# A change to a kernel

A Trainium2 kernel in Tile for eight cores. Each change is traced through the code before it is run; then its result is given, and at the end why.

## The inputs

From the reference program:

~~~python
kernel_name = 'mk_adj_preln_d1_adj_r2_a017d9'
_drawn_inputs = setup_float32
def setup_float32(seed: int=0):
    np.random.seed(seed)
    _w = jnp.asarray
    def _rec_inputs():
        import jax
        import jax.numpy as jnp
        _gk = jax.random.key(0)
        x = -0.0002928 + 1 * jax.random.normal(jax.random.fold_in(_gk, 1), (8192, 256), jnp.float32)
        _w = (1.0 + jnp.arange(8192, dtype=jnp.float32)) ** (-0.5)
        _w = _w / _w.mean()
        _pij = jnp.clip(0.000244141 * _w[:, None] * _w[None, :], 0.0, 1.0)
        _a = jax.random.uniform(jax.random.fold_in(_gk, 2), (8192, 8192)) < _pij
        _a = jnp.logical_or(_a, jnp.eye(8192, dtype=bool))
        _af = _a.astype(jnp.float32)
        _af = _af * jax.random.uniform(jax.random.fold_in(_gk, 3), (8192, 8192), jnp.float32, 0.05, 1)
        adj = _af
        return (x, adj)
    x, adj = _rec_inputs()
    def _L0_gnn_setup():
        import jax, jax.numpy as jnp
        import numpy as np
        EPS = 1e-08
        key = jax.random.key(0)
        k1, k2, k3, k4 = jax.random.split(key, 4)
        N, IN, OUT = (4096, 256, 256)
        x = jax.random.normal(k1, (N, IN), dtype=jnp.float32)
        adj = jax.random.uniform(k2, (N, N), dtype=jnp.float32)
        W = jax.random.normal(k3, (OUT, IN), dtype=jnp.float32) * (1.0 / np.sqrt(IN))
        b = jax.random.normal(k4, (OUT,), dtype=jnp.float32) * 0.01
        return {'x': x, 'adj': adj, 'W': W, 'b': b}
    _L0_gnn_all = _L0_gnn_setup()
    _L0_gnn_in = {k: v for k, v in _L0_gnn_all.items() if k in ('W', 'b')}
    del _L0_gnn_all
    return {'x': x, 'adj': adj, 'L0_gnn_W': _L0_gnn_in['W'], 'L0_gnn_b': _L0_gnn_in['b']}
def setup_float32(seed=0):
    import zlib
    import numpy as np
    out = dict(_drawn_inputs(seed))
    spreads = {}
    factors = {'L0_gnn_b': 7.393}
    for name, (base, spread) in spreads.items():
        noise = np.random.default_rng([zlib.crc32(name.encode()), seed]).standard_normal(out[name].shape)
        drawn = base * np.exp(spread * noise) if base else spread * noise
        out[name] = jnp.asarray(drawn.astype(out[name].dtype))
    for name, factor in factors.items():
        out[name] = (out[name] * factor).astype(out[name].dtype)
    return out
def setup_inputs():
    return {k: jnp.asarray(v).astype(jnp.bfloat16) for k, v in setup_float32(0).items()}
~~~

## The kernel

This version passes the check below.

~~~python
from concourse import mybir
import concourse.bass as bass
from concourse.masks import make_identity
from concourse.libnrt import ArmIdentity, PhysicalAddress
from concourse.replica_groups import get_dma_mask_from_physical
BF = mybir.dt.bfloat16
F32 = mybir.dt.float32
AF = mybir.ActivationFunctionType
ALU = mybir.AluOpType
ENG = mybir.EngineType
D = 256
NK = 8
NU = 16
GROUP = [list(range(8))]
ARMS = 128
PROMPT = (5, 6, 7, 8, 9)
NPE = 5
STEPS = [(u, None) for u in range(5)] + [(5, 0), (5, 1), (6, None), (7, 0), (7, 1), (8, 0), (9, 0), (8, 1), (9, 1),
                                         (10, None), (11, 0), (11, 1), (12, None), (13, 0), (13, 1), (14, None),
                                         (15, 0), (15, 1)]
FINAL = {u: s for s, (u, A) in enumerate(STEPS)}
PLACE = [(0, 0), (1, 0), (2, 0), (0, 0), (1, 0), (2, 0), (2, 1), (0, 0), (1, 0), (1, 1), (2, 0), (0, 0), (2, 1), (0, 1),
         (1, 0), (2, 0), (2, 1), (0, 0), (1, 0), (1, 1), (2, 0), (0, 0), (0, 1)]
DEFER = {4: 0, 6: 0}
SLOT = [0, 1, 2, 3, 4, 5, 6, 7, 8, 9, 10, 10, 11, 11, 11, 11]
PREP = {0: 0.9, 1: 0.6, 2: 0.3, 3: 0.6, 4: 0.3, 5: 0.6}
def input_shard_spec():
    rows = (("core_a", "core_b", "hbm"), None)
    return {"adj": rows, "x": rows}
def plan():
    load = [5.6, 9.2, 13.4, 17.3, 21.2, 23.5, 25.0, 28.9, 31.0, 32.7, 35.0, 36.9, 39.2, 41.5, 45.3, 47.5, 49.3, 53.0,
            54.9, 57.0, 60.8, 63.1, 64.7]
    t_z = [load[FINAL[u]] + (5.6 if u < NPE else 5.0 if u in PROMPT else 8.0) for u in range(NU)]
    t_z = [max(t_z[v] for v in range(NU) if SLOT[v] == SLOT[u]) for u in range(NU)]
    t_tr = {}
    for s, (u, A) in enumerate(STEPS):
        for half in range(2) if A is None else [A]:
            t_tr[u // 2, half] = load[s] + (2.8 if u < 2 else 1.7 if A == 0 else 2.3 if u < NPE else 3.5 if A is None else 3.5)
    events = [(load[FINAL[u]] + 0.95, 1.2, ("sum", u)) for u in range(NPE)]
    events += [(load[FINAL[u]] + 2.2, c, ("prep", u)) for u, c in PREP.items()]
    events.sort()
    todo = {m: list(range(NU)) for m in range(NK)}
    begun = set()
    items = [[] for _ in STEPS]
    t, s, c = 5.5, 0, 0.526
    while any(todo.values()):
        while s + 1 < len(STEPS) and load[s + 1] - 1.0 <= t and not any(e[2][1] <= STEPS[s][0] and FINAL[e[2][1]] <= s for e in events):
            s += 1
        if events and events[0][0] <= t + 0.5 * c:
            t0, cost, item = events.pop(0)
            items[s].append(item)
            t = max(t, t0) + cost
            continue
        best = None
        for m in range(NK):
            if not todo[m] or (m % 2 and m - 1 not in begun):
                continue
            u = todo[m][0]
            if t_tr[m, u // 8] > t or t_z[u] > t:
                continue
            left = len(todo[m]) if t < t_z[NU - 1] else 1000 - (m // 2 + 4 * (m % 2))
            if best is None or left > best[0]:
                best = (left, m, u)
        if best is None:
            if 0 < s <= FINAL[11]:
                items[s].append(None)
            t += 0.16
            continue
        _, m, u = best
        todo[m].pop(0)
        begun.add(m)
        items[s].append((m, u))
        t += c
    return items
def kernel(tc, ins, outs):
    nc = tc.nc
    adj, x, W, bvec = ins["adj"], ins["x"], ins["L0_gnn_W"], ins["L0_gnn_b"]
    out = outs[0]
    items = plan()
    pid = nc.sync.partition_id()
    phys = {ArmIdentity(k, n=ARMS).logical: k for k in range(ARMS)}
    with tc.sbuf_pool(name="res", bufs=1) as res, \
         tc.sbuf_pool(name="junkp", bufs=1) as junkp, \
         tc.sbuf_pool(name="work", bufs=2) as work, \
         tc.psum_pool(name="accp", bufs=1) as accp, \
         tc.psum_pool(name="psp", bufs=1) as psp, \
         tc.manual_schedule(engines={ENG.PE, ENG.DVE, ENG.Activation, ENG.SP, ENG.Pool}):
        prep_pool = tc.sbuf_pool(name="prep", bufs=1)
        prep = prep_pool.__enter__()
        adjT = [res.tile([128, 32, 128], F32, name=f"adjT{k}") for k in range(NK)]
        adjB = [t[:].bitcast(BF).rearrange("p b (i t) -> p b i t", t=2) for t in adjT]
        zr = [res.tile([128, 2, 2, D], BF, name=f"zr{u}") for u in range(NU)]
        natb = [res.tile([128, 2, 2048], BF, name=f"nat{i}") for i in range(3)]
        acc = [accp.tile([128, 2, D], F32, name=f"acc{m}") for m in range(4)]
        xh = [res.tile([128, 2, D], BF, name=f"x{h}") for h in range(4)]
        xs = [xh[k // 2][:, k % 2] for k in range(NK)]
        z0s = [res.tile([128, D], BF, name=f"z0_{k}") for k in range(NK)]
        dis = res.tile([128, NK], F32, name="dis")
        adj_q = adj[:, :].rearrange("i (a c) -> a i c", a=4)
        def load_step(s):
            (u, A), (j, half) = STEPS[s], PLACE[s]
            for I in range(2):
                rows = slice(64 * u + 32 * I, 64 * u + 32 * I + 32)
                if A is None:
                    for a in range(4):
                        nc.sync.dma_start(out=natb[j][32 * a:32 * a + 32, I], in_=adj[rows, 2048 * a:2048 * a + 2048])
                else:
                    for h in range(2):
                        c0, c1 = 1024 * h + 512 * A, 1024 * half + 512 * h
                        nc.sync.dma_start(out=natb[j][:, I, c1:c1 + 512], in_=adj_q[:, rows, c0:c0 + 512])
        x_v = x[:, :].rearrange("(h k p) d -> h p k d", p=128, k=2)
        w_nat = prep.tile([128, 2, D], BF, name="w_nat")
        b_bc = res.tile([128, D], BF, name="b_bc")
        nc.sync.dma_start(out=xh[0][:], in_=x_v[0])
        nc.scalar.dma_start(out=w_nat[:], in_=W[:, :].rearrange("(o p) d -> p o d", p=128))
        nc.scalar.dma_start(out=xh[1][:], in_=x_v[1])
        load_step(0)
        nc.sync.dma_start(out=xh[2][:], in_=x_v[2])
        load_step(1)
        nc.sync.dma_start(out=xh[3][:], in_=x_v[3])
        load_step(2)
        eps5 = res.tile([128, 1], F32, name="eps5")
        nc.vector.memset(eps5[:], 1e-5)
        eps8 = res.tile([128, 1], F32, name="eps8")
        nc.vector.memset(eps8[:], 1e-8)
        warm = res.tile([128, 1], F32, name="warm")
        nc.scalar.activation(warm[:], eps5[:], AF.Sqrt)
        ident = prep.tile([128, 128], BF, name="ident")
        make_identity(nc, ident[:])
        m32 = res.tile([128, 32], BF, name="m32")
        with nc.allow_low_precision(reason="zeros and ones"):
            nc.vector.tensor_reduce(m32[:], ident[:].rearrange("p (b i) -> p i b", b=4),
                                    axis=mybir.AxisListType.X, op=ALU.add)
        wT = prep.tile([128, 2, D], BF, name="wT")
        wps = psp.tile([128, 2, D], BF, name="tp")
        for ii in range(2):
            for o in range(2):
                nc.tensor.transpose(wps[:, ii, 128 * o:128 * o + 128], w_nat[:, o, 128 * ii:128 * ii + 128], ident[:])
        nc.scalar.copy(wT[:], wps[:])
        rstd = [res.tile([128, 2], F32, name=f"rstd{p}") for p in range(4)]
        mv = res.tile([128, 2, 2], F32, name="mv")
        st = res.tile([128, 2, 6], F32, name="st")
        nm = [res.tile([128, 2], F32, name=f"nm{p}") for p in range(4)]
        sv = [res.tile([128, 2], F32, name=f"sv{p}") for p in range(4)]
        ys, tps, yTs, zps = {}, {}, {}, {}
        def junk_act(n, rows=slice(0, 128)):
            return junkp.tile([128, 2048], mybir.dt.uint8, name="ja")[rows, 0:n]
        def prep_n(p, j):
            nc.scalar.activation(junk_act(D), xh[p][:, j], AF.Copy, scale=-1.0 / D, accum_out=nm[p][:, j:j + 1])
        def prep_v(p, j):
            nc.scalar.activation(junk_act(D), xh[p][:, j], AF.Square, bias=nm[p][:, j:j + 1],
                                 accum_out=sv[p][:, j:j + 1])
        def prep_q(p):
            nc.scalar.activation(rstd[p][:], sv[p][:], AF.Sqrt, bias=eps5[:], scale=1.0 / D)
        def prep_r(p):
            nc.vector.reciprocal(rstd[p][:], rstd[p][:])
        def prep_y(p, j):
            k = 2 * p + j
            ys[k] = prep.tile([128, D], BF, name="y", bufs=4)
            if p:
                nc.scalar.activation(ys[k][:], xs[k], AF.Relu, bias=nm[p][:, j:j + 1])
            else:
                nc.vector.tensor_scalar(ys[k][:], xs[k], mv[:, j, 0:1], 0.0, op0=ALU.subtract, op1=ALU.max)
        def prep_t(p):
            tp = tps[p] = psp.tile([128, 2, 2, 128], BF, name="tp")
            for j in range(2):
                for ii in range(2):
                    nc.tensor.transpose(tp[:, j, ii], ys[2 * p + j][:, 128 * ii:128 * ii + 128], ident[:])
        def prep_c(p):
            yTs[p] = prep.tile([128, 2, 2, 128], BF, name="yT")
            nc.scalar.copy(yTs[p][:], tps[p][:])
        def prep_m(p):
            zps[p] = psp.tile([128, 2, D], F32, name=f"zp{p % 2}")
            for j in range(2):
                for ii in range(2):
                    nc.tensor.matmul(zps[p][:, j], lhsT=yTs[p][:, j, ii], rhs=wT[:, ii], start=ii == 0, stop=ii == 1)
        def prep_z(k):
            nc.scalar.activation(z0s[k][:], zps[k // 2][:, k % 2], AF.Copy, scale=rstd[k // 2][:, k % 2:k % 2 + 1])
        for j in range(2):
            nc.vector.bn_stats(st[:, j], xs[j])
        for j in range(2):
            nc.vector.bn_aggr(mv[:, j], st[:, j])
        for j in range(2):
            prep_y(0, j)
        nc.scalar.activation(rstd[0][:], mv[:, :, 1], AF.Sqrt, bias=eps5[:], scale=1.0)
        prep_r(0)
        prep_t(0)
        prep_c(0)
        for j in range(2):
            prep_n(1, j)
            prep_v(1, j)
        for j in range(2):
            prep_y(1, j)
        dve_fill = {1: [(prep_r, 1)], 3: [(prep_r, 2)], 4: [(prep_r, 3)]}
        pe_fill = {0: [(prep_m, 0), (prep_t, 1)], 1: [(prep_m, 1)], 2: [(prep_t, 2)], 3: [(prep_m, 2)], 4: [(prep_t, 3)],
                   5: [(prep_m, 3)]}
        stats = {p: [(f, p, j) for f in (prep_n, prep_v) for j in range(2)] for p in range(2, 4)}
        relus = {p: [(prep_y, p, j) for j in range(2)] for p in range(2, 4)}
        act_fill = {0: [(prep_z, 1), (prep_q, 1), (prep_c, 1)], 1: stats[2] + relus[2] + [(prep_q, 2)],
                    2: [(prep_z, 2), (prep_z, 3), (prep_c, 2)] + stats[3],
                    3: relus[3] + [(prep_q, 3), (prep_z, 4), (prep_z, 5)], 4: [(prep_c, 3)], 9: [(prep_z, 6)],
                    11: [(prep_z, 7)]}
        parts = [res.tile([128, 2, 2], F32, name=f"parts{i}") for i in range(6)]
        for ps in parts:
            nc.gpsimd.memset(ps[:], 0.0)
        def run(table, u):
            for f, *args in table.get(u, []):
                f(*args)
        idle = acc[3][:, 0]
        started = [False] * NK
        def unit_product(m, u):
            bank = acc[m // 2]
            for b in range(2):
                for t in range(2):
                    st_ = (m % 2 == 0) and not started[m]
                    started[m] = True
                    nc.tensor.matmul(bank[:, m % 2], lhsT=adjB[m][:, 2 * u + b, :, t], rhs=zr[u][:, b, t],
                                     start=st_, stop=u == NU - 1 and b == 1 and t == 1, skip_group_check=True)
        gats = {}
        split = {u for u, A in STEPS if A is not None}
        def parts_of(u):
            return parts[u % 4] if u in split else parts[4 + u % 2]
        sqs = {}
        rs = psp.tile([128, D], F32, name="rs")
        deg5 = res.tile([128, 1], F32, name="deg5")
        def sum_rows(u):
            for c in range(0, 2048, D):
                for I in range(2):
                    r0 = 64 * (u % 2) + 32 * I
                    nc.tensor.matmul(rs[r0:r0 + 32], lhsT=m32[:], rhs=natb[PLACE[FINAL[u]][0]][:, I, c:c + D],
                                     start=c == 0, stop=c == 2048 - D, skip_group_check=True)
        def gather(u):
            ps = parts_of(u)
            gat = gats[u] = work.tile([32, 4, 4], F32, name="gat")
            eng = nc.vector if u in PROMPT else nc.gpsimd
            for q in range(4):
                eng.tensor_copy(gat[:, q], ps[32 * q:32 * q + 32].rearrange("p i j -> p (i j)"))
        def root(u):
            if u < NPE:
                rows = slice(64 * (u % 2), 64 * (u % 2) + 64)
                nc.scalar.activation(junk_act(D, rows), rs[rows], AF.Copy, accum_out=deg5[rows])
                sq = sqs[u] = work.tile([128, 1], F32, name="sq")
                nc.scalar.activation(sq[rows], deg5[rows], AF.Sqrt, bias=eps8[rows], scale=1.0)
            else:
                deg = work.tile([32, 2], F32, name="deg")
                nc.vector.tensor_reduce(deg[:], gats[u][:].rearrange("p q (i j) -> p i q j", i=2),
                                        axis=mybir.AxisListType.XY, op=ALU.add)
                sq = sqs[u] = work.tile([32, 2], F32, name="sq2")
                nc.scalar.activation(sq[:], deg[:], AF.Sqrt, bias=eps8[0:32], scale=1.0)
        def invert(u):
            k, b0 = u // 2, 64 * (u % 2)
            if u < NPE:
                nc.vector.reciprocal(dis[b0:b0 + 64, k:k + 1], sqs[u][b0:b0 + 64])
            else:
                for I in range(2):
                    nc.vector.reciprocal(dis[b0 + 32 * I:b0 + 32 * I + 32, k:k + 1], sqs[u][:, I:I + 1])
        with tc.collective(replica_groups=GROUP, shared_outs=[z[:] for z in zr], sems=SLOT[-1] + 2) as cc:
            sems = cc.sems
            def send(u):
                k, b0 = u // 2, 64 * (u % 2)
                z = z0s[k]
                nc.vector.tensor_scalar(z[b0:b0 + 64], z0s[k][b0:b0 + 64], dis[b0:b0 + 64, k:k + 1], None,
                                        op0=ALU.mult)
                for t in range(2):
                    n = cc.remote_dma_broadcast_einops(
                        zr[u][:, :, t], z[b0 + t:b0 + 64:2], remote_sem=sems[SLOT[u]], local_sem=sems[-1],
                        repeat="R (b q) f -> S (R q) b f", sizes=dict(q=16))
                if u == NU - 1 or SLOT[u] != SLOT[u + 1]:
                    mine = [v for v in range(NU) if SLOT[v] == SLOT[u]]
                    cc.wait_inc(sems[SLOT[u]], 2 * len(mine) * n, acquire=[zr[v][:] for v in mine])
            def freed_by(s):
                whole = STEPS[s][1] is None
                return max((FINAL[STEPS[r][0]] if STEPS[r][0] < NPE else r for r in range(s) if PLACE[r][0] == PLACE[s][0] and
                            (whole or STEPS[r][1] is None or PLACE[r] == PLACE[s])), default=-1)
            pending, loaded = None, 3
            for _ in range(10):
                nc.tensor.matmul(idle, lhsT=ident[:], rhs=xs[0], start=True, stop=True, skip_group_check=True)
            for s, (u, A) in enumerate(STEPS):
                k, h = u // 2, u % 2
                j, half = PLACE[s]
                nat, ps = natb[j], parts_of(u)
                def act_sum(I, i, c0, c1):
                    nc.scalar.activation(junk_act(c1 - c0), nat[:, I, c0:c1], AF.Copy, accum_out=ps[:, I, i:i + 1])
                def dve_sum(I, i, c0, c1):
                    jd = junkp.tile([128, 1024], BF, name="jd")
                    nc.vector.tensor_scalar(jd[:, 0:c1 - c0], nat[:, I, c0:c1], 1.0, None, op0=ALU.mult, op1=ALU.add,
                                            accum_out=ps[:, I, i:i + 1])
                def transpose(I):
                    n, c0, b0 = (32, 0, 0) if A is None else (16, 1024 * half, 16 * A)
                    src = nat[:, I, c0:c0 + 64 * n].bitcast(F32).rearrange("p (h b q) -> p b h q", h=2, q=16)
                    nc.vector.transpose(adjT[k][:, b0:b0 + n, 64 * h + 32 * I:64 * h + 32 * I + 32], src)
                final = s == FINAL[u]
                prompt = final and u in PROMPT
                c0 = 1024 * half
                if u < NPE:
                    for I in range(2):
                        transpose(I)
                        if not I:
                            run(dve_fill, u)
                elif A is None:
                    act_sum(0, 0, 0, 2048)
                    transpose(0)
                    if pending is not None:
                        root(pending)
                    act_sum(1, 0, 0, 1024)
                    dve_sum(1, 1, 1024, 2048)
                    if pending is not None:
                        invert(pending)
                        send(pending)
                    transpose(1)
                else:
                    act_sum(0, A, c0, c0 + 1024)
                    transpose(0)
                    if pending in DEFER:
                        invert(pending)
                        send(pending)
                    (dve_sum if A or u == 9 else act_sum)(1, A, c0, c0 + 1024)
                    if not prompt:
                        transpose(1)
                    if pending is not None and pending not in DEFER:
                        root(pending)
                        invert(pending)
                        send(pending)
                pending = None
                for item in items[s]:
                    if item is None:
                        nc.tensor.matmul(idle, lhsT=ident[:], rhs=wT[:, 0], start=True, stop=True, skip_group_check=True)
                    elif item[0] == "sum":
                        v = item[1]
                        sum_rows(v)
                        root(v)
                        if v == 0:
                            run(pe_fill, 0)
                            prep_z(0)
                        if v not in DEFER:
                            invert(v)
                            send(v)
                    elif item[0] == "prep":
                        if item[1]:
                            run(pe_fill, item[1])
                    elif s < len(STEPS) - 1:
                        unit_product(*item)
                if final:
                    run(act_fill, u)
                if u == 10 and final:
                    prep_pool.__exit__(None, None, None)
                    recv_pool = tc.sbuf_pool(name="recvp", bufs=1)
                    recvp = recv_pool.__enter__()
                    extra = [recvp.tile([128, 7, D], BF, name=f"extra{i}") for i in range(2)]
                if final and u >= NPE:
                    gather(u)
                if prompt:
                    root(u)
                    if A is not None:
                        transpose(1)
                    if u not in DEFER:
                        invert(u)
                        send(u)
                if final and (u in DEFER or u >= NPE and not prompt):
                    pending = u
                while loaded < len(STEPS) and freed_by(loaded) <= s:
                    load_step(loaded)
                    loaded += 1
                if s == len(STEPS) - 3:
                    nc.sync.dma_start(out=b_bc[:], in_=bvec[:].unsqueeze(0).to_broadcast([128, D]))
            root(NU - 1)
            invert(NU - 1)
            send(NU - 1)
            cc.wait_inc(sems[-1], 2 * NU * nc.gpsimd.remote_dma_broadcast_local_sem_inc, block_collective=True)
        for m in range(NK):
            nc.vector.tensor_tensor(out=xs[m], in0=xs[m], in1=b_bc[:], op=ALU.add)
        recv = [natb[m // 2][:, m % 2, 0:7 * D].rearrange("p (r f) -> p r f", r=7) for m in range(6)] \
            + [e[:] for e in extra]
        with tc.collective(replica_groups=GROUP, shared_outs=[n[:] for n in natb] + [e[:] for e in extra],
                           sems=NK + 1) as cc:
            sems = cc.sems
            done = [0] * NK
            for lst in items[:-1]:
                for item in lst:
                    if item and isinstance(item[0], int):
                        done[item[0]] += 1
            order = []
            for m, v in items[-1]:
                unit_product(m, v)
                done[m] += 1
                if done[m] == NU:
                    order.append(m)
                    nc.vector.scalar_tensor_tensor(out=xs[m], in0=acc[m // 2][:, m % 2], scalar=dis[:, m:m + 1],
                                                   in1=xs[m], op0=ALU.mult, op1=ALU.add)
            for arm in tc.SwitchCoreId([ENG.Pool], n=ARMS):
                rank = arm.logical % 8
                dst = phys[arm.logical - rank]
                pa_ = ArmIdentity(dst, n=ARMS).pa
                if rank:
                    for m in order:
                        mask = get_dma_mask_from_physical(int(arm), dst)
                        cc.remote_dma(recv[m][:, rank - 1], xs[m], remote_sem=sems[m], local_sem=sems[NK],
                                      pid=pa_.pnc, routing_id=pa_.rid, dma_engine_mask=mask)
                    cc.wait_inc(sems[NK], NK * bin(mask).count("1"), block_collective=True)
                else:
                    n = 0
                    for r in range(1, 8):
                        n += bin(get_dma_mask_from_physical(phys[arm.logical + r], int(arm))).count("1")
                    cc.wait_entry_barrier(synchronizes=[recv[order[0]]])
                    for m in order:
                        cc.wait_inc(sems[m], n, acquire=[recv[m]])
            out_v = out[:, :].rearrange("(r m p) d -> m p r d", r=8, m=NK)
            with tc.If(pid == 0):
                for m in order:
                    nc.sync.dma_start(out=out_v[m, :, 0], in_=xs[m])
                    nc.sync.dma_start(out=out_v[m, :, 1:8], in_=recv[m])
        recv_pool.__exit__(None, None, None)
~~~

## The check

Each version is built for the chip and then run in the instruction-level simulator with its race detector on. The run must end, and the outputs must be finite and agree with the reference within bounds. A version can fail by a data race, a semaphore race, a deadlock, NaN or inf, wrong values, a read of memory that it has not written, or a refusal by the build. The simulator fills memory that was never written with NaN and refuses most reads of bytes that still belong to an earlier tile. Tile gives a tile its slot at its first write; tiles of one tag take their slots in the order in which the code first writes them, while other ready work may be reordered; a deadlock over slots is found when the kernel is built.

## Change 1, to the kernel above

~~~diff
--- before.py
+++ after.py
@@ -14,7 +14,7 @@
 GROUP = [list(range(8))]
 ARMS = 128
 PROMPT = (5, 6, 7, 8, 9)
-NPE = 5
+NPE = 6
 STEPS = [(u, None) for u in range(5)] + [(5, 0), (5, 1), (6, None), (7, 0), (7, 1), (8, 0), (9, 0), (8, 1), (9, 1),
                                          (10, None), (11, 0), (11, 1), (12, None), (13, 0), (13, 1), (14, None),
                                          (15, 0), (15, 1)]
@@ -297,6 +297,9 @@
                         transpose(I)
                         if not I:
                             run(dve_fill, u)
+                            if pending is not None:
+                                invert(pending)
+                                send(pending)
                 elif A is None:
                     act_sum(0, 0, 0, 2048)
                     transpose(0)
~~~

### Trace

1. The hunks.
   - `NPE = 5` becomes 6. This reaches the planner's "sum" events, `t_z`, `t_tr`, `freed_by`, the branch of the step loop, `root`, `invert` and the gather condition. It moves u=5 (steps 5 and 6, both halves of `natb[2]`) onto the PE row-sum path with PSUM tile `rs`. `PROMPT` stays `(5, 6, 7, 8, 9)`.
   - The second hunk adds `invert(pending)` and `send(pending)` after `transpose(0)` in the `u < NPE` branch. It touches `dis`, `z0s`, `zr` and `sems`.

2. Does the added hunk flush u=4 exactly once? At s=4, `u in DEFER` sets `pending = 4`. At s=5 u=5 < 6, so I=0 runs `invert(4)` and `send(4)`, then `pending = None`. Item ("sum", 4), due at 22.15, calls `root(4)` and skips the send because 4 is in DEFER. The planner cannot pass s=4 while that event is queued, since `e[2][1] <= STEPS[s][0] and FINAL[e[2][1]] <= s` holds. So `sqs[4]` exists first. For s=1, pending 0 is flushed the same way, with `root(0)` placed in items[0]. Previously the whole-tile branch was not taken for s=1, so how was u=0 flushed? `DEFER = {4: 0, 6: 0}` has keys 4 and 6 only, so 0 is not deferred; correction: no pending exists before s=4.

3. Is the PE sum right for a split unit? `sum_rows(5)` reads `natb[PLACE[6][0]]` = `natb[2]`, columns 0 to 2047 in eight pieces of 256. Step 5 fills columns 0:1024 and step 6 fills 1024:2048, with partition 32a+i for quarter a and row i. All 8192 columns of each row are covered, and `m32` folds the four quarters. Output rows are 64:96 and 96:128 of `rs`, matching `b0 = 64`. Column order is irrelevant to a sum.

4. Could `natb[2]` be overwritten before that sum? Step 10 reloads (2,0). `freed_by(10)` takes r=5 with u=5 < 6, giving FINAL[5]=6, where it formerly gave 5. Event ("sum", 5) is due at 25.0+0.95=25.95. Step 6 opens once t reaches 24.0, and the event blocks s=7, so it lies in items[6]. Items are emitted before the load loop of s=6, hence the read precedes the reload in code.

5. What does items[6] do for v=5? It calls `sum_rows(5)` and `root(5)`; then `if v not in DEFER` is true, so `invert(5)` and `send(5)` run. `send(5)` scales `z0s[2][64:128]` in place by `dis[64:128, 2]`, issues two broadcasts (t=0,1) into `zr[5]`, and waits `2 * n` on `sems[5]`.

6. Does anything else send u=5? At s=6, `prompt = final and u in PROMPT` is True. `gather` is skipped by `u >= NPE`. But `if prompt:` still runs: `root(5)` again, then `transpose(1)` again (identical data into `adjT[2]`), then `invert(5)` and `send(5)` a second time, because 5 is not in DEFER. Nothing in that block excludes u < NPE. `pending` stays None, as 5 is neither deferred nor non-prompt.

7. Effect on data. The second `tensor_scalar` writes `z[b0:b0 + 64]` in place, so the rows hold z0·dis². The first pair of broadcasts reads those same bytes. Their completion is on `sems[-1]`, and the printed wait on it is the one after the step loop, `cc.wait_inc(sems[-1], 2 * NU * ...)`. The recv wait on `sems[5]` counts arrivals at this core, not this core's finished reads for every peer. So no printed wait orders the DVE write after the outgoing reads. The Trainium skill's DMA page says that only the full completion increment shows a transfer has landed.

8. The receiving side has the same fault. A peer that acquired `zr[5]` after the first 2n increments may run `unit_product(m, 5)` while another core's second broadcast rewrites `zr[5]`. No wait on the sender covers that peer's matmul reads.

9. Semaphores. Two waits of 2n on `sems[5]` now have four broadcasts per core; a fast core's second increments can stand in for a slow core's first. On `sems[-1]`, 34 broadcasts meet a wait for `2 * NU` = 32, so two are not accounted for. Even if all this were ordered, `zr[5]` would carry z0·dis² and give wrong values.

10. Remaining places. `rs` is rewritten only by later `sum_rows`, none after v=5, so the duplicate `root(5)` reads intact sums. `dve_fill` has no key 5. Tag "sq" gains two more small tiles and no meaningful space. `prep_m(3)` follows `prep_c(3)` from u=4.

11. Forecast: the duplicated `send(5)` breaks the version. The unordered in-place rewrite of `z0s[2]` under outgoing broadcasts comes first in time; the rewrite of `zr[5]` and the miscounted semaphores follow, with dis² values beneath. A data race ranks first, a semaphore race second. How the builder treats a surplus of increments is not shown.

Verdict before the run: it fails with a data race (chance of passing: 3 in 100).

### Result

The version failed with a data race.

~~~text
concourse.bass_interp.WorkerRaceCondition: Worker process crashed during simulation: 1 (exit code 1), 6 (exit code 1), 7 (exit code 1)
Worker 1 raised bass_rust.RaceCondition: Single-core race (core 0)
WRITE(z0_2_153) without proper synchronization with prior op READ(z0_2_153) that updates collective_12_88 to 176, but this WRITE only waited on collective_12_88 >= 0. The prior op reads the source of core 0's remote-DMA group 11: 1 of 8 directions arrived; core 0 semaphore 106: arrival value 2, this WRITE is ordered after 0 (semaphore values counted in increments since the start of the program).
Prior Instruction I-621 :  PL RemoteDMABroadcastHostgenTriggerAnt wait:S[DVE_88]>=39 out=[dt.bfloat16@zr5_129_set:[[1024, 128], [512, 2], [1, 256]]] in=[dt.bfloat16@z0_2_153_set+16384:[[512, 32], [1, 256]]] contiguous_bytes=512 remote_sem=106 remote_sem_name=collective_5_88 local_sem_update=SyncUpdate(sync_type='semaphore', id=113, ant_name='collective_12_88', update_mode='sem-add-imm', update_value=16, update_reg=None) src_stride_d=0 src_stride_i=8388608 src_stride_j=524288 dst_stride_s=4194304 dst_stride_i=1024 dst_stride_j=262144 dim_i=2 dim_j=16 dst_shared=False cce=0 cce_dtype=0 replica_g [cut]
Current Instruction I-639 : DVE TensorScalarPtr wait:S[DVE_88]>=41 out=[dt.bfloat16@z0_2_153_set+16384:[[256, 64], [1, 256]]] in=[dt.bfloat16@z0_2_153_set+16384:[[256, 64], [1, 256]], dt.float32@dis_159_set+514:[[8, 64], [1, 1]]] op0=AluOpType.mult reverse0=False op1=AluOpType.bypass reverse1=False apply_transpose=False is_tensor_scalar_addr=False is_scalar_tensor_tensor=False is_tensor_tensor_scan=False negate_second_output=False  update:S[DVE_88]++1 layer=timed_kernel
Prior Instruction Traceback:
File "kernel.py", line 340, in kernel
send(v)
File "kernel.py", line 265, in send
n = cc.remote_dma_broadcast_einops(
~~~

## Trying a fix

Step 6 found it, and step 7 the race: I-621 is a broadcast from `send(v)`, line 340, still reading z0_2_153; I-639 is the second `send(5)`'s scaling, ordered after 0 on semaphore 106, arrival value 2. The prompt block must leave out units below `NPE`.

~~~diff
--- before.py
+++ after.py
@@ -291,5 +291,5 @@
                     nc.vector.transpose(adjT[k][:, b0:b0 + n, 64 * h + 32 * I:64 * h + 32 * I + 32], src)
                 final = s == FINAL[u]
-                prompt = final and u in PROMPT
+                prompt = final and u in PROMPT and u >= NPE
                 c0 = 1024 * half
                 if u < NPE:
~~~

Unit 5 is now rooted, inverted and sent only by its "sum" item, so there are 32 broadcasts for the wait of `2 * NU`. Both transposes of step 6 precede items[6], `pending` stays None, and unit 6 is still deferred. The planner places products of unit 5 from 30.6 on, after the send near 25.95. The remaining risk is a fault in the new order that the race hid, or rounding of the PE sum; both look small. Chance of passing: 88 in 100.

The patched version passed the check.

The pass confirms that one send of unit 5 is enough. It does not show the peers' `zr[5]` side or the counts separately, and the patched version was not run on a chip. The patch cures the fault: the second in-place scale is gone, not ordered or hidden. It gives up only the duplicate root, transpose, inversion and send. The 5 left in `PROMPT` is now idle, and no further place needs mending.

## Why change 1 failed

The rule is that each unit reaches `send` once. Each `send` scales `z[b0:b0 + 64]` in place and then broadcasts those rows, and the `cc.wait_inc(sems[SLOT[u]], ...)` beside it acquires only `zr`, so nothing there holds a second scale back.

Before the change, `NPE = 5` gave unit 5 no sum item, and the prompt block was its one way to `send`.

On a chip the double send would do harm. By the Trainium skill's DMA page, only the full completion count shows a transfer done, so VectorE may overwrite rows still being read. Even when ordered, the rows would carry dis squared (not run).

The trace in hindsight. Steps 6 and 7 decided it: the second `send(5)` from `if prompt:` and the in-place write under outgoing reads.

Two steps have false words. Step 2 says "For s=1, pending 0 is flushed the same way"; in fact unit 0 is never pending and its own sum item sends it, as that step's last sentence concedes. Step 8 lets a peer's `unit_product(m, 5)` run after only the first 2n increments; in fact `t_z[5]` is 25.0 + 5.6 = 30.6 and s=7 opens near 28, so the code emits such products after both sends, and since each `cc.wait_inc` only declares a further count for later accesses of `zr[5]`, they wait for both counts.

The counts hold: 34 broadcasts against `2 * NU` = 32, and event 5 at 25.95.

The first result settles that the in-place write races. It leaves the `zr[5]` rewrite and the surplus counts untested. The patched version has neither: one send of unit 5 restores 32 broadcasts.

To carry over. When a constant moves a unit from one handling path to another, check every membership test that selects a path, so that exactly one reaches its `send`; the source rows of a remote send must not be written again before that send's reads of them are known complete, by its local completion or, as the message counts them, by the arrival of all its directions, and an in-place scale run a second time gives wrong values even then.
